# A change to a kernel

A Trainium2 kernel in raw Bass. Each change is traced through the code before it is run; then its result is given, and at the end why.

## The inputs

From the reference program:

~~~python
kernel_name = 'mk_gps_d1_gnn_r8_de25e9'
~~~

The reference program's inputs, by name, type and shape:

~~~text
x: float32 [2500, 256]
src: int32 [80000]
dst: int32 [80000]
L0_gnn_W_l: float32 [256, 256]
L0_gnn_W_r: float32 [256, 256]
L0_gnn_att: float32 [4, 64]
L0_gnn_bias: float32 [256]
L0_gnn_gamma: float32 [256]
L0_gnn_beta: float32 [256]
L0_mix_W_qk: float32 [2, 256, 256]
L0_mix_b_qk: float32 [2, 256]
L0_mix_W_v: float32 [256, 256]
L0_mix_b_v: float32 [256]
L0_mix_gamma: float32 [256]
L0_mix_beta: float32 [256]
L0_ffn_gate_w: float32 [256, 8]
L0_ffn_gate_b: float32 [8]
L0_ffn_w1: float32 [8, 256, 1024]
L0_ffn_b1: float32 [8, 1024]
L0_ffn_w2: float32 [8, 1024, 256]
L0_ffn_b2: float32 [8, 256]
~~~

## The kernel

This version passes the check below. Parts that the changes do not touch are left out, as marked.

~~~python
from contextlib import ExitStack
import concourse.bass as bass
from concourse import mybir
F32 = mybir.dt.float32
BF16 = mybir.dt.bfloat16
I32 = mybir.dt.int32
I16 = mybir.dt.int16
U32 = mybir.dt.uint32
ALU = mybir.AluOpType
ACT = mybir.ActivationFunctionType
AX = mybir.AxisListType
P = 128
NODES, DIM = 2500, 256
# ... lines 14 to 53 left out
CONSTANTS = 20 * 16
# ... lines 55 to 69 left out
def sem_set(nc, ctx, prefix, names):
    sems = {}
    for name in names.split():
        if name[-1] == "*":
            sems[name[:-1]] = [semaphore(nc, ctx, f"{prefix}_{name[:-1]}{i}") for i in range(2)]
        else:
            sems[name] = semaphore(nc, ctx, f"{prefix}_{name}")
    return sems
def semaphore(nc, ctx, name):
    if isinstance(ctx, list):
        ctx.append(nc.alloc_semaphore(name=name))
        return ctx[-1]
    return ctx.enter_context(nc.semaphore(name))
# ... lines 83 to 86 left out
def memory(nc, ctx):
    m = Memory()
    def sb(name, shape, dt=F32):
        return ctx.enter_context(nc.sbuf_tensor(name, shape, dt))
# ... lines 91 to 93 left out
    m.ones = sb("ones", [P, P])
# ... lines 95 to 97 left out
    m.x = sb("x_rows", [P, TILES, DIM])
# ... lines 99 to 102 left out
    m.b_mix = sb("b_mix", [P, DIM])
# ... lines 104 to 111 left out
    m.bank = [ctx.enter_context(nc.psum_tensor(f"bank{i}", [P, 512], F32)) for i in range(8)]
    m.bias = sb("gat_bias", [P, DIM])
    m.gamma = sb("gat_gamma", [P, DIM])
    m.beta = sb("gat_beta", [P, DIM])
    m.gate_w = sb("gate_w", [P, 2, EXPERTS])
    m.gate_b = sb("gate_b", [P, EXPERTS])
    m.constants = ctx.enter_context(nc.semaphore("constants"))
    m.prepared = ctx.enter_context(nc.semaphore("prepared"))
    m.weights_in = [ctx.enter_context(nc.semaphore(f"weights_in{q}")) for q in range(2)]
    m.met = ctx.enter_context(nc.semaphore("met"))
    m.loaded = [ctx.enter_context(nc.semaphore(f"att_loaded{r}")) for r in range(4)]
    m.gathered = [ctx.enter_context(nc.semaphore(f"att_gathered{r}")) for r in range(RING)]
    m.shifted = ctx.enter_context(nc.semaphore("lam_shifted"))
# ... lines 125 to 131 left out
def shared_memory(nc, ctx, m):
    def sb(name, shape, dt=F32):
        return ctx.enter_context(nc.sbuf_tensor(name, shape, dt))
    m.ring = sb("gathered_rows", [P, RING * G, ROW])
    m.cols = sb("lambda_cols", [P, 2, 4])
# ... lines 137 to 160 left out
def back_memory(nc, ctx, m):
    def sb(name, shape, dt=F32):
        return ctx.enter_context(nc.sbuf_tensor(name, shape, dt))
# ... lines 164 to 167 left out
def rstd_pool(pool, out, var, halves):
    return pool.tensor_tensor(out, var, halves, ALU.pow)
def survey(nc, ctx, m, a):
    sb = lambda name, shape, dt=F32: ctx.enter_context(nc.sbuf_tensor(name, shape, dt))
    s = sem_set(nc, m.front, "sur", "ends att blank ones ident tri ids iotas later zeros half var rstd xn aug chain "
                "wa scaled norm fixed endsps passed walkps places shifts gathered fetched links shiftps turned turnps taken linksps tables stored linked "
                "xtps xt right left hi keys rest mid xr xl peak base pair maxps peaks top topps bottom")
    FOURS = TILES // 4
# ... lines 176 to 237 left out
    junk2 = ring_view(m, 1, P, 4, QUADS)
    times = sb("n_times", [P, TILES])
    own = sb("n_own", [P, TILES])
    st = sb("a_st", [P, 2, 4, 6])
    mv = sb("a_mv", [P, TILES, 2])
    ve = sb("a_ve", [P, TILES])
    rs = sb("a_rs", [P, TILES])
    neghalf = sb("a_neghalf", [P, 4])
    rest = sb("a_rest", [P, 2, DIM])
    xl = sb("a_xl", [P, 4, ROW])
    xr3 = sb("a_xr3", [P, RIGHTS, ROW3], BF16)
    mx = sb("l_mx", [P, 2])
    ps_x = [m.bank[0], m.bank[1]]
    ps_l = [m.bank[2], m.bank[3]]
    ps_rk = [m.bank[0], m.bank[1], m.bank[2], m.bank[3]]
    ps_ends = [m.bank[4], m.bank[5]]
    ps_turn = [m.bank[4], m.bank[5]]
    ps_walk = m.bank[6][:, 256:256 + 3 * CHUNKS].rearrange("p (c k) -> p c k", k=3)
    ps_shift = m.bank[6][:, 320:320 + 2 * CHUNKS].rearrange("p (k c) -> p k c", k=2)
    ps_next = m.bank[6][:, 384:384 + CHUNKS]
    ps_base = m.bank[7][0:1, 0:QUADS]
    ps_held = m.bank[7][:, QUADS:2 * QUADS]
    ps_links = m.bank[7][0:4 * CHUNKS, 2 * QUADS:2 * QUADS + P]
    ps_max = m.bank[0][:, 0:2 * P]
    ps_top = m.bank[1][0:1, 0:DIM]
    ps_less = m.bank[6][:, 0:DIM]
    half = 512
    def by_sub(column):
        return column.unsqueeze(2).to_broadcast([P, CHUNKS, P])
    with nc.Block() as block:
        @block.sync
        def _(sp):
            full = TILES - 1
            def load_x(b):
                tiles = range(4 * b, min(4 * b + 4, full))
                sp.dma_start(m.x[:, tiles[0]:tiles[-1] + 1, :],
                             a.x[tiles[0] * P:(tiles[-1] + 1) * P, :].rearrange("(t p) c -> p t c", p=P)).then_inc(fill[b], 16)
            def load_weight(out, w, k):
                for h in range(2):
                    sp.dma_start(out(h), w[h * P:h * P + P, :]).then_inc(weights[k], 16)
            sp.dma_start(ends_i[:, :], a.dst.rearrange("(g e) -> g e", e=P)[:, P - 1:P].rearrange("g e -> e g"),
                         allow_slow_non_contiguous=True).then_inc(s["ends"], 16)
            load_x(0)
            sp.dma_start(att_raw[:, :], a.att.rearrange("h c -> (h c)").partition_broadcast(P)).then_inc(s["att"], 16)
            load_weight(lambda h: w_l[:, h, 0:DIM], a.W_l, 0)
            for b in range(1, FOURS):
                load_x(b)
            sp.wait_ge(s["blank"], 1)
            sp.dma_start(m.x[0:LAST, full, :], a.x[full * P:NODES, :]).then_inc(fill[FOURS - 1], 16)
            load_weight(lambda h: w_rk[:, h, 0, :], a.W_r, 1)
            load_weight(lambda h: w_rk[:, h, 1, :], a.W_qk[1], 1)
            for h in range(2):
                for i, vec in ((3, a.b_qk[1, :]), (0, a.mix_gamma), (1, a.mix_beta), (2, a.b_qk[0, :])):
                    sp.dma_start(m.cols[:, h, i:i + 1], vec[h * P:h * P + P].unsqueeze(1)).then_inc(m.constants, 16)
            sp.dma_start(m.bk_row[:, :], a.b_qk[1, :].unsqueeze(0)).then_inc(m.constants, 16)
            sp.dma_start(m.bv[:, :], a.b_v.partition_broadcast(P)).then_inc(m.constants, 16)
            for t, vec in ((m.bias, a.bias), (m.gamma, a.gamma), (m.beta, a.beta)):
                sp.dma_start(t[:, :], vec.partition_broadcast(P)).then_inc(m.constants, 16)
            for h in range(2):
                sp.dma_start(m.gate_w[:, h, :], a.gate_w[h * P:h * P + P, :]).then_inc(m.constants, 16)
                sp.dma_start(m.w_q[:, h, :], a.W_qk[0, h * P:h * P + P, :]).then_inc(m.constants, 16)
                sp.dma_start(m.w_v[:, h, :], a.W_v[h * P:h * P + P, :]).then_inc(m.constants, 16)
            sp.dma_start(m.gate_b[:, :], a.gate_b.partition_broadcast(P)).then_inc(m.constants, 16)
# ... lines 301 to 326 left out
        @block.gpsimd
        def _(pool):
            def roots(b):
                cols = slice(4 * b, 4 * b + 4)
                pool.wait_ge(s["var"], b + 1)
                rstd_pool(pool, rs[:, cols], ve[:, cols], neghalf[:, :]).then_inc(s["rstd"], 1)
# ... lines 333 to 344 left out
            pool.memset(m.ones[:, :], 1.0).then_inc(s["ones"], 1)
            pool.memset(m.ident[:, :], 0.0).then_inc(s["ones"], 1)
# ... lines 347 to 353 left out
            pool.wait_ge(s["ones"], 2)
# ... lines 355 to 379 left out
            pool.affine_select(out=m.tri[:, :], in_=m.ones[:, :], compare_op=ALU.is_ge, fill=0.0, base=0,
                               pattern=[[1, P]], channel_multiplier=-1).then_inc(s["tri"], 1)
            first_rows()
        @block.vector
        def _(dve):
            ch = Chain(dve, s["chain"], 0)
            def variances(b):
# ... lines 387 to 394 left out
                dve.tensor_scalar(ve[:, 4 * b:4 * b + 4], mv[:, 4 * b:4 * b + 4, 1], LN_EPS, None, ALU.add).then_inc(s["var"], 1)
            def normals(b):
                dve.wait_ge(s["rstd"], b + 1)
# ... lines 398 to 417 left out
            def passes():
                dve.wait_ge(s["iotas"], 3)
                dve.tensor_copy(number[:, :], number_i[:, :]).then_inc(s["chain"], 1)
                dve.tensor_scalar(limit[:, :], number_i[:, :], float(SPAN), None, ALU.mult).then_inc(s["chain"], 1)
                dve.tensor_scalar(hit[:, :, :], turn_i[:, :, :], 0.0, None, ALU.is_equal).then_inc(s["chain"], 1)
                dve.tensor_copy(m.lane[:, :], ids[:, 0:1, 0]).then_inc(s["chain"], 1)
                dve.wait_ge(s["ends"], 16)
                dve.tensor_copy(ends[:, :], ends_i[:, :]).then_inc(s["chain"], 1)
                dve.wait_ge(s["chain"], 4)
                dve.tensor_reduce(turn[:, :], hit[:, :, :], AX.X, ALU.add).then_inc(s["chain"], 1)
                dve.tensor_scalar(quadrant[:, :], m.lane[:, :], float(SPAN), None, ALU.is_ge).then_inc(s["chain"], 1)
                dve.wait_ge(s["chain"], 7)
                dve.tensor_copy(lanes[:, :, :], turn[:, :].unsqueeze(2).to_broadcast([PASSES, G, SPAN])).then_inc(s["chain"], 1)
# ... lines 431 to 475 left out
            def final_rows():
                dve.tensor_scalar(own[:, :], m.lane[:, 0:1].to_broadcast([P, TILES]), float(-P), None, ALU.add).then_inc(s["wa"], 1)
# ... lines 478 to 480 left out
                dve.tensor_scalar(start[:, 0, :], walk[:, 0, :], float(SPAN), None, ALU.mult).then_inc(s["chain"], 1)
                dve.tensor_scalar(start[:, 1, :], walk[:, 2, :], float(LAST_BASE), float(SPAN), ALU.min, ALU.mult).then_inc(s["chain"], 1)
                dve.tensor_scalar(start[:, 2, :], walk[:, 1, :], float(-P), 1.0, ALU.mult, ALU.add).then_inc(s["chain"], 1)
# ... lines 484 to 505 left out
            def source_rows():
                dve.wait_ge(s["fetched"], 16 * CHUNKS)
                dve.tensor_copy(src[:, :, :], src_i[:, :, :]).then_inc(s["turned"], 1)
            def span_offsets():
                dve.tensor_tensor(rel[:, :, :], dst[:, :, :], by_sub(start[:, 0, :]), ALU.subtract).then_inc(s["chain"], 1)
                dve.tensor_tensor(cyc[:, :, :], dst[:, :, :], by_sub(start[:, 2, :]), ALU.add).then_inc(s["chain"], 1)
# ... lines 512 to 518 left out
            def cyclic_lanes():
                dve.wait_ge(s["chain"], ch.n)
                dve.tensor_tensor(cyc[:, :, :], cyc[:, :, :], inside[:, :, :], ALU.mult).then_inc(s["turned"], 1)
                dve.tensor_tensor(rel[:, :, :], dst[:, :, :], by_sub(start[:, 1, :]), ALU.subtract).then_inc(s["chain"], 1)
# ... lines 523 to 527 left out
                dve.tensor_tensor(rows[:, :, 1:P], dst[:, :, 1:P], dst[:, :, 0:P - 1], ALU.not_equal).then_inc(s["chain"], 1)
# ... lines 529 to 531 left out
                dve.tensor_tensor(single[:, :], dst[:, :, 0], dst[:, :, P - 1], ALU.is_equal).then_inc(s["chain"], 1)
                dve.tensor_tensor(same[:, 0, :], ps_shift[:, 0, :], dst[:, :, 0], ALU.is_equal).then_inc(s["chain"], 1)
                dve.tensor_tensor(same[:, 1, :], ps_shift[:, 1, :], walk[:, 0, :], ALU.is_equal).then_inc(s["chain"], 1)
# ... lines 535 to 537 left out
                dve.tensor_scalar(rows[:, :, 1:P], rows[:, :, 1:P], -BIG, None, ALU.mult).then_inc(s["chain"], 1)
# ... lines 539 to 553 left out
                dve.tensor_tensor(links[:, 0, :], single[:, :], join[:, 0:CHUNKS], ALU.mult).then_inc(s["chain"], 1)
                dve.tensor_copy(links[:, 1, :], join[:, 0:CHUNKS]).then_inc(s["chain"], 1)
                ch.n += 2
                ch.step(dve.tensor_scalar(goes_on[:, :], ps_next, inner1[:, 0:1], None, ALU.mult))
                dve.tensor_tensor(links[:, 2, :], single[:, :], goes_on[:, :], ALU.mult).then_inc(s["chain"], 1)
                dve.tensor_copy(links[:, 3, :], goes_on[:, :]).then_inc(s["chain"], 1)
# ... lines 560 to 568 left out
            def key_tops():
                dve.wait_ge(m.constants, CONSTANTS)
                dve.wait_ge(s["maxps"], 1)
                ch.step(dve.tensor_reduce(mx[:, :], ps_max.rearrange("p (h n) -> p h n", h=2), AX.X, ALU.max))
                dve.tensor_tensor(mx[:, :], mx[:, :], m.cols[:, :, 3], ALU.add).then_inc(s["top"], 1)
# ... lines 574 to 629 left out
        @block.tensor
        def _(pe):
            def end_rows():
                pe.wait_ge(s["ones"], 1)
                pe.wait_ge(s["chain"], 5)
                pe.matmul(ps_ends[0][0:PASSES, :], m.ones[0:1, 0:PASSES], ends[:, 0:half], start=True, stop=True)
                pe.matmul(ps_ends[1][0:PASSES, 0:GROUPS - half], m.ones[0:1, 0:PASSES], ends[:, half:GROUPS], start=True, stop=True).then_inc(s["endsps"], 1)
            def walks():
                pe.wait_ge(s["passed"], 2)
                pe.wait_ge(s["pair"], 2)
                for c in range(CHUNKS):
                    cols = slice(c * P, c * P + P)
                    pe.matmul(ps_walk[:, c, 0:2], passed[:, 0, cols], pair[:, :], start=True, stop=True)
                    last = pe.matmul(ps_walk[:, c, 2:3], passed[:, 1, cols], pair[:, 0:1], start=True, stop=True)
# ... lines 644 to 654 left out
            def turn_sources():
                pe.wait_ge(s["turned"], 1)
# ... lines 657 to 659 left out
            def turn_lanes():
                pe.wait_ge(s["turned"], 2)
# ... lines 662 to 697 left out
            def key_tops():
# ... lines 699 to 707 left out
                pe.matmul(ps_less, m.ones[0:1, :], m.bk_row[:, :], start=True, stop=True).then_inc(m.shifted, 1)
# ... lines 709 to 734 left out
        @block.scalar
# ... lines 736 to 770 left out
STORE_LAG = CLOSE_LAG + 4
SHARED = QUADS - WEIGH_LAG
class Quad:
    def __init__(self, turn, slot):
        self.turn, self.slot = turn + slot // RING, slot % RING
        self.k = self.turn * RING + self.slot
        self.at = self.slot % RUN
        self.run = self.turn * 2 + self.slot // RUN
    def ago(self, n):
        return Quad(self.turn, self.slot - n)
    def of(self, n):
        return self.turn * (RING // n) + self.slot // n
    def known(self):
        return isinstance(self.k, int)
    def since(self, first):
        return not self.known() or self.k >= first
    def exists(self):
        return not self.known() or 0 <= self.k < QUADS
def over_quads(eng, body, behind=0):
    for slot in range(RING):
        body(Quad(0, slot))
    with eng.Fori(1, TURNS - 1) as turn:
        for slot in range(RING):
            body(Quad(turn, slot))
    for slot in range(RING + behind):
        body(Quad(TURNS - 1, slot))
def attend(nc, ctx, m, a):
    sb = lambda name, shape, dt=F32: ctx.enter_context(nc.sbuf_tensor(name, shape, dt))
    s = sem_set(nc, m.sems, "att", "init idx sel edges summed relu score lin turned run top ends heads fwd bwd carried drop cols raised tops topped diff rr f fac ex prod selt agg old acc rows* links fixed shares")
    sl = sem_set(nc, m.sems, "lam", "chain less e ctxps ctx wqps wq turnedps turned lamps lam var rstd bn mixps mix rowed x clear")
    loaded, gathered = m.loaded, m.gathered
    stored = [m.sems.enter_context(nc.semaphore(f"att_stored{r}")) for r in range(4)]
    idx = [sb(f"e_idx{q}", [P, SUBS_RUN], I32) for q in range(2)]
    xl = m.ring
    drow, xr = m.drow, m.xr
    sel = sb("e_sel", [P, 2, QUAD_EDGES], BF16)
    edge = sb("e_edge", [P, 2, G, DIM])
    score = sb("e_score", [P, 2, HEADS, SUBS_RUN])
    rows = sb("e_rows", [P, 2, ROWS])
    fwd_link = sb("e_fwd_link", [1, HEADS, SUBS_RUN + 1], BF16)
    bwd_link = sb("e_bwd_link", [1, HEADS, SUBS_RUN], BF16)
    run = sb("e_run", [P, P])
    top = sb("e_top", [P, P])
    raised = sb("e_raised", [P, P])
    tops = sb("e_tops", [P, P])
    heads = sb("e_heads", [1, HEADS, SUBS_RUN + 1])
    fwd = sb("e_fwd", [1, 2, HEADS, SUBS_RUN + 1])
    bwd = sb("e_bwd", [1, P + 1])
    carried = sb("e_carried", [1, 2, HEADS, SUBS_RUN])
    cols = sb("e_cols", [P, 2])
    drop = sb("e_drop", [1, HEADS])
    rr = sb("e_rr", [1, HEADS])
    f = sb("e_f", [1, HEADS])
    diff = sb("e_diff", [P, 2, HEADS, SUBS_RUN])
    prod = sb("e_prod", [P, 2, G, HEADS, HCOLS])
    selt = sb("e_selt", [P, 2, G, P])
    acc = sb("e_acc", [P, 4, HEADS, HCOLS])
    old = sb("e_old", [P, HEADS, HCOLS])
    rz = sb("l_rz", [P, 2])
    lam = sb("l_lam", [P, 2, DIM])
    st = sb("l_st", [P, 2, 6])
    mv = sb("l_mv", [P, 2, 2])
    ve = sb("l_ve", [P, 2])
    rs = sb("l_rs", [P, 2])
    sc = sb("l_sc", [P, 2])
    neghalf = sb("l_neghalf", [P, 2])
    wqt = sb("l_wqt", [P, 2, DIM])
    ctxt, ctx_turned = m.ctxt, m.w_q
    ps_shift = m.bank[6][:, 0:DIM]
    ps_ctx = [m.bank[4][:, 0:DIM + 1], m.bank[5][:, 0:DIM + 1]]
    ps_wide = m.bank[6]
    ps_lam = m.bank[4]
    FOURS = TILES // 4
    ps_edge = [[m.bank[0], m.bank[1]], [m.bank[2], m.bank[3]]]
    ps_agg = [m.bank[4][:, 0:ACC], m.bank[5][:, 0:ACC]]
    ps_turn = m.bank[6][:, 0:P]
    ps_ends = m.bank[6][0:1, P:3 * P]
    ps_cols = m.bank[6][:, 3 * P:3 * P + 2]
    ps_fac = m.bank[6][:, 3 * P + 4:3 * P + 4 + HEADS]
    att_relu = m.bank[7][:, 0:DIM]
    lane_up = m.bank[7][:, DIM:DIM + P]
    back = slice(None, None, -1)
    def flat(t):
        return t.rearrange("p h c -> p (h c)")
    def spread_link(kind, o):
        row = m.links[0:1, kind, bass.ds(o.run * SUBS_RUN, SUBS_RUN)]
        return row.unsqueeze(1).to_broadcast([1, HEADS, SUBS_RUN])
    with nc.Block() as block:
        @block.sync
        def _(sp):
            def load(q):
                r = q.slot % 4
                if q.since(4):
                    sp.wait_ge(s["sel"], q.k - 3)
                    sp.wait_ge(s["edges"], q.k - 3)
                    settle(sp, m)
                base = sp.value_load(m.base[0:1, bass.ds(q.k, 1)], min_val=0, max_val=LAST_BASE)
                sp.dma_start(drow[:, r, :], m.d_rel[bass.ds(q.k * G, G), :].rearrange("g e -> (g e)").partition_broadcast(P)).then_inc(loaded[r], 16)
                sp.dma_start(xr[:, r, :], m.d_xr[bass.ds(base * SPAN, P), :]).then_inc(loaded[r], 16)
            def load_rows(q):
                p = q.slot // RUN
                if q.since(2 * RUN):
                    sp.wait_ge(s["tops"], q.run - 1)
                    settle(sp, m)
                subs = bass.ds(q.run * SUBS_RUN, SUBS_RUN)
                sp.dma_start(rows[:, p, :], m.d_rows[subs, :].unsqueeze(0).to_broadcast([HEADS, SUBS_RUN, ROWS])).then_inc(s["rows"][p], 16)
            def store(q):
                r = q.slot % 4
                sp.wait_ge(s["acc"], q.k + 1)
                settle(sp, m)
                sp.dma_start(m.d_hist[bass.ds(q.k * P, P), :], flat(acc[:, r, :, :])).then_inc(stored[r], 16)
            def reload(b):
                tiles = slice(4 * b, min(4 * b + 4, TILES - 1))
                if b == 0:
                    sp.wait_ge(sl["ctxps"], 1)
                sp.dma_start(m.x[:, tiles, :], a.x[tiles.start * P:tiles.stop * P, :].rearrange("(t p) c -> p t c", p=P)).then_inc(sl["x"], 16)
                if b == FOURS - 1:
                    sp.dma_start(m.x[0:LAST, TILES - 1, :], a.x[(TILES - 1) * P:NODES, :]).then_inc(sl["x"], 16)
            def blank_slots(q):
                sp.wait_ge(sl["clear"], 1)
                settle(sp, m)
                sp.dma_start(m.d_in[bass.ds((q.of(RUN) - 2) * BLANK, BLANK), :].rearrange("(p r) c -> p r c", r=2),
                             m.blank.unsqueeze(1).to_broadcast([BLANK // 2, 2, PACK])).then_inc(m.prepared, 16)
            def quad(q):
                if q.exists():
                    if q.since(4):
                        load(q)
                    if q.at == 0:
                        load_rows(q)
                if not q.known() and q.at == 4:
                    blank_slots(q)
                if q.known() and QUADS <= q.k < QUADS + FOURS:
                    reload(q.k - QUADS)
                if q.since(STORE_LAG):
                    store(q.ago(STORE_LAG))
            over_quads(sp, quad, behind=STORE_LAG)
            sp.wait_ge(m.prepared, 16 * BLANKS)
            for r in range(4):
                sp.wait_ge(stored[r], 16 * (QUADS // 4))
        @block.gpsimd
        def _(pool):
            def quad(q):
                p = q.slot // RUN
                if q.at == 0 and not q.known():
                    pool.wait_ge(s["idx"], q.run - 1)
                if q.known() and q.k < EARLY:
                    return
                for g in range(G):
                    if g % 2 == 0 and q.since(RING):
                        pool.wait_ge(s["prod"], (q.k - RING) * 2 + g // 2 + 1)
                    if g % 2 == 0:
                        settle(pool, m)
                    at = q.at * G + g
                    column = m.idx[:, q.k * G + g:q.k * G + g + 1] if q.known() else idx[p][:, at:at + 1]
                    pool.indirect_dma_start(xl[:, q.slot * G + g, :], None, m.d_xl, bass.IndirectOffsetOnAxis(
                        ap=column, axis=0)).then_inc(gathered[q.slot], 16)
                if q.known() and q.k == RING - 1:
                    pool.wait_ge(sl["var"], 2)
                    rstd_pool(pool, rs[:, :], ve[:, :], neghalf[:, :]).then_inc(sl["rstd"], 1)
            over_quads(pool, quad)
            pool.wait_ge(sl["mix"], 2)
            pool.tensor_tensor(m.b_mix[:, :], m.b_mix[:, :], m.beta[:, :], ALU.add).then_inc(sl["rowed"], 1)
            pool.wait_ge(sl["rowed"], 1)
            pool.wait_ge(sl["x"], 16 * (FOURS + 1))
            for b in range(FOURS):
                four = m.x[:, 4 * b:4 * b + 4, :]
                pool.tensor_tensor(four, four, m.b_mix[:, :].unsqueeze(1).to_broadcast([P, 4, DIM]), ALU.add)
        @block.vector
        def _(dve):
            dve.tensor_copy(att_relu, m.att_relu[:, :]).then_inc(s["fixed"], 1)
            dve.tensor_copy(lane_up, m.lane_up[:, :]).then_inc(s["fixed"], 1)
            dve.memset(fwd_link[:, :, :], -BIG).then_inc(s["init"], 1)
            dve.memset(fwd[:, :, :, :], -BIG).then_inc(s["init"], 1)
            dve.memset(bwd[:, :], -BIG).then_inc(s["init"], 1)
            dve.memset(acc[:, :, :, :], 0.0).then_inc(s["init"], 1)
            dve.memset(neghalf[:, :], -0.5).then_inc(sl["var"], 1)
            dve.wait_ge(s["init"], 4)
            dve.wait_ge(s["fixed"], 2)
            lamed = Chain(dve, sl["chain"], 0)
            def keys_less(b):
                if b == 0:
                    dve.wait_ge(m.shifted, 1)
                keys = m.keys[:, 4 * b:4 * b + 4, :]
                less = dve.tensor_tensor(keys, keys, ps_shift.unsqueeze(1).to_broadcast([P, 4, DIM]), ALU.add)
                if b < FOURS - 1:
                    less.then_inc(sl["less"], 1)
                else:
                    lamed.step(less)
                    dve.tensor_scalar(m.keys[:, TILES - 1, :], m.keys[:, TILES - 1, :], 0.0, None, ALU.min).then_inc(sl["less"], 1)
            def lambda_rows():
                dve.wait_ge(sl["ctx"], 2)
                lamed.step(dve.reciprocal(rz[:, :], ctxt[:, :, DIM]))
                dve.wait_ge(sl["lamps"], 1)
                dve.memset(m.blank, 0.0).then_inc(sl["clear"], 1)
                for half in range(2):
                    lamed.step(dve.scalar_tensor_tensor(out=lam[:, half, :], in0=ps_lam[:, half * DIM:half * DIM + DIM],
                                                        scalar=rz[:, half:half + 1], in1=m.bv, op0=ALU.mult, op1=ALU.add))
                    lamed.step(dve.bn_stats(st[:, half, :], lam[:, half, :]), settled=m)
                    lamed.step(dve.bn_aggr(mv[:, half, :], st[:, half, :]))
                dve.tensor_scalar(ve[:, :], mv[:, :, 1], LN_EPS, None, ALU.add).then_inc(sl["var"], 1)
            def lambda_normal():
                dve.wait_ge(sl["rstd"], 1)
                lamed.step(dve.tensor_tensor(sc[:, :], rs[:, :], m.cols[:, :, 0], ALU.mult))
                for half in range(2):
                    lamed.step(dve.tensor_scalar(lam[:, half, :], lam[:, half, :], mv[:, half, 0:1], sc[:, half:half + 1],
                                                 ALU.subtract, ALU.mult))
                    dve.tensor_scalar(lam[:, half, :], lam[:, half, :], m.cols[:, half, 1:2], None, ALU.add).then_inc(sl["bn"], 1)
# ... lines 978 to 991 left out
            def relus(q):
                b = q.slot % 2
                dve.scalar_tensor_tensor(out=edge[:, b, 0:2, :], in0=ps_edge[b][0][:, :].rearrange("p (g c) -> p g c", g=2), scalar=0.0,
                                         in1=m.att_relu[:, :].unsqueeze(1).to_broadcast([P, 2, DIM]),
                                         op0=ALU.max, op1=ALU.mult).then_inc(s["relu"], 1)
                dve.wait_ge(s["summed"], q.k + 1)
                dve.scalar_tensor_tensor(out=edge[:, b, 2:4, :], in0=edge[:, b, 2:4, :], scalar=0.0,
                                         in1=att_relu.unsqueeze(1).to_broadcast([P, 2, DIM]),
# ... lines 1000 to 1005 left out
            def spread(q):
# ... lines 1007 to 1009 left out
                dve.tensor_tensor(selt[:, b, :, :], lane_up.unsqueeze(1).to_broadcast([P, G, P]),
                                  m.cyclic[:, bass.ds(q.k * G, G)].unsqueeze(2).to_broadcast([P, G, P]),
# ... lines 1012 to 1024 left out
            def share_weights(q):
                b = q.slot % 2
                dve.wait_ge(s["ex"], q.k + 1)
                dve.tensor_tensor(prod[:, b, 2:4, :, 0:HEAD], xl[:, q.slot * G + 2:q.slot * G + 4, 0:DIM].rearrange("p g (h c) -> p g h c", h=HEADS),
                                  prod[:, b, 2:4, :, HEAD:HCOLS].to_broadcast([P, 2, HEADS, HEAD]), ALU.mult).then_inc(s["shares"], 1)
# ... lines 1030 to 1034 left out
            def scan_on(o):
                p = o.slot // RUN
                dve.wait_ge(s["turned"], o.run + 1)
# ... lines 1038 to 1068 left out
            def raise_tops(o):
                p = o.slot // RUN
                dve.wait_ge(s["cols"], 2 * o.run + 1)
                dve.tensor_copy(cols[:, :], ps_cols).then_inc(s["cols"], 1)
                dve.wait_ge(s["cols"], 2 * o.run + 2)
                dve.scalar_tensor_tensor(out=raised[:, :], in0=rows[:, p, PEN:PEN + P], scalar=cols[:, 0:1], in1=top[:, :],
                                         op0=ALU.add, op1=ALU.max).then_inc(s["raised"], 1)
            def raise_more(o):
                p = o.slot // RUN
                dve.wait_ge(s["raised"], o.run + 1)
                dve.scalar_tensor_tensor(out=tops[:, :], in0=rows[:, p, PEN + P:ROWS], scalar=cols[:, 1:2], in1=raised[:, :],
# ... lines 1080 to 1087 left out
            def rescale(o):
# ... lines 1089 to 1091 left out
                dve.scalar_tensor_tensor(out=old[:, :, :], in0=ps_fac.unsqueeze(2).to_broadcast([P, HEADS, HCOLS]), scalar=1.0,
# ... lines 1093 to 1147 left out
        @block.tensor
        def _(pe):
            def contexts(b):
# ... lines 1151 to 1154 left out
                if b == FOURS - 1:
                    last.then_inc(sl["ctxps"], 1)
            def query_weights():
                pe.wait_ge(sl["less"], FOURS)
                for half in range(2):
                    for inn in range(2):
                        last = pe.transpose(ps_wide[:, half * DIM + inn * P:half * DIM + inn * P + P],
                                            m.w_q[:, inn, half * P:half * P + P], m.ident[:, :])
                last.then_inc(sl["wqps"], 1)
            def turn_contexts():
                pe.wait_ge(sl["ctx"], 2)
                pe.wait_ge(sl["wq"], 1)
                for inn in range(2):
                    for half in range(2):
                        last = pe.transpose(ps_wide[:, inn * DIM + half * P:inn * DIM + half * P + P],
                                            ctxt[:, half, inn * P:inn * P + P], m.ident[:, :])
                last.then_inc(sl["turnedps"], 1)
            def lambda_rows():
                pe.wait_ge(sl["turned"], 1)
                for half in range(2):
                    for inn in range(2):
                        last = pe.matmul(ps_lam[:, half * DIM:half * DIM + DIM], ctx_turned[:, inn, half * P:half * P + P], m.w_v[:, inn, :],
                                         start=(inn == 0), stop=(inn == 1))
                last.then_inc(sl["lamps"], 1)
            def mix_weights():
                pe.wait_ge(sl["bn"], 2)
                pe.wait_ge(s["old"], 1)
                for inn in range(2):
                    for half in range(2):
                        last = pe.matmul(ps_wide[:, inn * DIM:inn * DIM + DIM], wqt[:, half, inn * P:inn * P + P], lam[:, half, :],
                                         start=(half == 0), stop=(half == 1))
                last.then_inc(sl["mixps"], 1)
            def mix_row():
                pe.wait_ge(sl["mix"], 1)
                for half in range(2):
                    last = pe.matmul(ps_wide[:, 0:DIM], m.cols[:, half, 2:3].to_broadcast([P, P]), lam[:, half, :], start=(half == 0), stop=(half == 1))
                last.then_inc(sl["mixps"], 1)
            def edges(q):
                r, b = q.slot % 4, q.slot % 2
                pe.wait_ge(loaded[r], (q.of(4) + 1) * 32)
                pe.wait_ge(s["sel"], q.k + 1)
                if q.since(2):
                    pe.wait_ge(s["summed"], q.k - 1)
                    pe.wait_ge(s["relu"], 2 * q.k - 3)
                for g in (2, 3, 0, 1):
                    out = ps_edge[b][g // 2][:, g % 2 * DIM:g % 2 * DIM + DIM]
                    for part in range(3):
                        last = pe.matmul(out, sel[:, b, g * P:g * P + P], xr[:, r, part * DIM:part * DIM + DIM],
                                         start=(part == 0), stop=(part == 2 and g >= 2))
                    if g < 2:
                        if g == 0:
                            pe.wait_ge(gathered[q.slot], (q.turn + 1) * 64)
                        last = pe.matmul(out, m.ident[:, :], xl[:, q.slot * G + g, 0:DIM], start=False, stop=True)
                last.then_inc(s["edges"], 1)
            def turn_scores(o):
                p = o.slot // RUN
                pe.wait_ge(s["lin"], o.run + 1)
                if o.since(RUN):
                    pe.wait_ge(s["diff"], o.run)
                    pe.wait_ge(s["old"], o.run)
                if o.known() and o.k == 0:
                    pe.wait_ge(sl["turned"], 1)
                pe.transpose(ps_turn, flat(score[:, p, :, :]), m.ident[:, :]).then_inc(s["turned"], 1)
            def take_ends(o):
                pe.wait_ge(s["top"], o.run + 1)
# ... lines 1220 to 1223 left out
            def carry_cols(o):
# ... lines 1225 to 1228 left out
                last.then_inc(s["cols"], 1)
# ... lines 1230 to 1238 left out
            def sums(q):
# ... lines 1240 to 1243 left out
                if q.known() and q.k == 0:
                    pe.wait_ge(sl["var"], 2)
# ... lines 1246 to 1251 left out
            def quad(q):
# ... lines 1253 to 1268 left out
                if q.known():
# ... lines 1270 to 1281 left out
                    if q.k == RING - 1:
                        pe.wait_ge(sl["mix"], 2)
                        settle(pe, m)
            over_quads(pe, quad, behind=CLOSE_LAG)
        @block.scalar
        def _(act):
# ... lines 1288 to 1315 left out
            def quad(q):
# ... lines 1317 to 1324 left out
                if q.known() and q.k == CLOSE_LAG + 2:
                    act.wait_ge(sl["mixps"], 1)
                    act.copy(m.w_mix[:, :, :].rearrange("p h d -> p (h d)"), ps_wide[:, :]).then_inc(sl["mix"], 1)
                if q.known() and q.k == CLOSE_LAG + 3:
                    act.wait_ge(sl["mixps"], 2)
                    act.copy(m.b_mix[:, :], ps_wide[:, 0:DIM]).then_inc(sl["mix"], 1)
                if q.since(WEIGH_LAG):
                    weights(q.ago(WEIGH_LAG))
            for b in range(FOURS):
                act.wait_ge(sl["less"], b + 1)
                act.activation(m.keys[:, 4 * b:4 * b + 4, :], m.keys[:, 4 * b:4 * b + 4, :], ACT.Exp).then_inc(sl["e"], 1)
            act.wait_ge(sl["wqps"], 1)
            act.copy(wqt[:, :, :].rearrange("p h d -> p (h d)"), ps_wide[:, :]).then_inc(sl["wq"], 1)
            act.wait_ge(sl["ctxps"], 1)
            for half in range(2):
                act.copy(ctxt[:, half, :], ps_ctx[half]).then_inc(sl["ctx"], 1)
            act.wait_ge(sl["turnedps"], 1)
            act.copy(ctx_turned.rearrange("p h d -> p (h d)"), ps_wide[:, :]).then_inc(sl["turned"], 1)
            act.wait_ge(s["init"], 4)
            over_quads(act, quad, behind=WEIGH_LAG)
def node_update(nc, ctx, m, a):
    sb = lambda name, shape, dt=F32: ctx.enter_context(nc.sbuf_tensor(name, shape, dt))
    s = sem_set(nc, m.sems, "upd", "init row den share out neg_part low_e mixps hid joined stats1 aggr1 var1 rstd1 turned x1 stats2 aggr2 var2 rstd2 shift norm normps normt logits gex gexed oh posps gate_chain packed placed kept scattered")
    fetched = [m.sems.enter_context(nc.semaphore(f"upd_fetched{b}")) for b in range(TILES // 4)]
    bias, gamma, gate_w, gate_b = m.bias, m.gamma, m.gate_w, m.gate_b
    FOURS = TILES // 4
# ... lines 1351 to 1362 left out
    shift = sb("u_shift", [P, TILES])
    neghalf = sb("u_neghalf", [P, 4])
    pack = sb("u_pack", [P, TILES, PACK])
    norms = pack[:, :, 0:DIM]
    x1 = pack[:, :, HEAD_COLS:PACK]
    normt = sb("u_normt", [P, 2, DIM])
    mx = sb("u_mx", [P, TILES])
    lg = sb("u_lg", [P, TILES, EXPERTS])
    ex = sb("u_ex", [P, TILES, EXPERTS])
    tot = sb("u_tot", [P, TILES])
    best = sb("u_best", [P, TILES])
    which = sb("u_which", [P, TILES])
    hot = sb("u_hot", [P, TILES, EXPERTS])
    before = sb("u_before", [P, TILES + 1, EXPERTS])
    pos = sb("u_pos", [P, TILES, EXPERTS])
    posr = sb("u_posr", [P, TILES])
    dropped = sb("u_dropped", [P, TILES])
    at = sb("u_at", [P, TILES])
    place_all = sb("u_place_all", [P, TILES], I32)
    ps_mix = [[m.bank[0], m.bank[1]], [m.bank[2], m.bank[3]]]
    ps_t = [m.bank[4], m.bank[5]]
    ps_log = m.bank[6][:, 0:TILES * EXPERTS]
    ps_pos = m.bank[7][:, 0:TILES * EXPERTS]
    def flat(t):
        return t[:, :, :].rearrange("p a b -> p (a b)")
    def four(row):
        return row[:, :].unsqueeze(1).to_broadcast([P, 4, DIM])
    def mix(n):
        return ps_mix[n // 4 % 2][n % 4 // 2][:, n % 2 * DIM:n % 2 * DIM + DIM]
    with nc.Block() as block:
        @block.sync
        def _(sp):
            for b in range(FOURS):
                sp.wait_ge(fetched[b], 64)
            for e in range(2):
                load_expert(sp, m, a, e, e)
            for b in range(FOURS):
                sp.wait_ge(s["x1"], 4 * b + 4)
                if b < FOURS - 1:
                    sp.dma_start(a.out[4 * b * P:(4 * b + 4) * P, :].rearrange("(t p) c -> p t c", p=P), x1[:, 4 * b:4 * b + 4, :]).then_inc(s["kept"], 16)
            full = TILES - 1
            sp.dma_start(a.out[4 * (FOURS - 1) * P:full * P, :].rearrange("(t p) c -> p t c", p=P), x1[:, 4 * (FOURS - 1):full, :]).then_inc(s["kept"], 16)
            sp.dma_start(a.out[full * P:NODES, :], x1[0:LAST, full, :]).then_inc(s["kept"], 16)
            sp.wait_ge(s["kept"], 16 * (FOURS + 1))
        @block.gpsimd
        def _(pool):
            def dispatch(b):
                pool.wait_ge(s["packed"], b + 3)
                pool.wait_ge(s["placed"], b + 1)
                pool.wait_ge(s["norm"], 4 * b + 4)
                for n in range(4 * b, 4 * b + 4):
                    pool.indirect_dma_start(m.d_in, bass.IndirectOffsetOnAxis(ap=place_all[:, n:n + 1], axis=0),
                                            pack[:, n, :], None, bounds_check=TRASH - 1, oob_is_err=False).then_inc(s["scattered"], 16)
            pool.memset(neghalf[:, :], -0.5).then_inc(s["init"], 1)
            pool.memset(before[:, 0:1, :], 0.0).then_inc(s["init"], 1)
            pool.memset(pack[:, :, DIM + 2:HEAD_COLS], 0.0).then_inc(s["packed"], 1)
            def fetch(b):
                for n in range(4 * b, 4 * b + 4):
# ... lines 1421 to 1425 left out
            def roots(b, var, ve, rs, done):
                cols = slice(4 * b, 4 * b + 4)
                pool.wait_ge(s[var], b + 1)
                rstd_pool(pool, rs[:, cols], ve[:, cols], neghalf[:, :]).then_inc(s[done], 1)
# ... lines 1430 to 1444 left out
        @block.scalar
# ... lines 1446 to 1474 left out
        @block.vector
        def _(dve):
            dve.wait_ge(m.constants, CONSTANTS)
# ... lines 1478 to 1480 left out
            experts_row = m.expert_row[:, :].unsqueeze(1).to_broadcast([P, 4, EXPERTS])
            def each(t, tiles):
                return t[:, tiles].unsqueeze(2).to_broadcast([P, 4, EXPERTS])
            def logits(b):
# ... lines 1485 to 1487 left out
                ch.step(dve.tensor_tensor(lg[:, tiles, :], log, gate_b[:, :].unsqueeze(1).to_broadcast([P, 4, EXPERTS]), ALU.add))
# ... lines 1489 to 1521 left out
            def mean_rows(b):
# ... lines 1523 to 1531 left out
                dve.tensor_tensor(out[:, q, :, :].rearrange("p n (h c) -> p (n h) c", h=HEADS), sums[:, :, 0:HEAD],
                                  den[:, q, :].unsqueeze(2).to_broadcast([P, 4 * HEADS, HEAD]), ALU.mult).then_inc(s["share"], 1)
                dve.wait_ge(s["share"], b + 1)
                dve.tensor_tensor(out[:, q, :, :], out[:, q, :, :], four(bias), ALU.add).then_inc(s["out"], 1)
# ... lines 1536 to 1549 left out
            def residual(b):
                q, tiles = b % 2, slice(4 * b, 4 * b + 4)
                for i in range(4):
                    n = 4 * b + i
                    dve.scalar_tensor_tensor(out=hid[:, q, i, :], in0=hid[:, q, i, :], scalar=mv1[:, n, 0:1], in1=gamma[:, :],
                                             op0=ALU.subtract, op1=ALU.mult).then_inc(s["turned"], 1)
                dve.wait_ge(s["rstd1"], b + 1)
                dve.wait_ge(s["mixps"], 4 * b + 4)
                for i in range(4):
                    n = 4 * b + i
                    dve.wait_ge(s["turned"], n + 1)
                    dve.scalar_tensor_tensor(out=x1[:, n, :], in0=hid[:, q, i, :], scalar=rs1[:, n:n + 1], in1=mix(n),
# ... lines 1562 to 1572 left out
                dve.wait_ge(s["rstd2"], b + 1)
                dve.scalar_tensor_tensor(out=shift[:, tiles], in0=mv2[:, tiles, 0], scalar=-1.0, in1=rs2[:, tiles],
                                         op0=ALU.mult, op1=ALU.mult).then_inc(s["shift"], 1)
            for b in range(FOURS + 5):
                if 3 <= b < FOURS + 3:
                    shifts(b - 3)
                if 4 <= b < FOURS + 4:
                    logits(b - 4)
                if 5 <= b:
                    places(b - 5)
                if b < FOURS:
                    mean_rows(b)
                if 1 <= b < FOURS + 1:
                    hidden(b - 1)
                if 2 <= b < FOURS + 2:
                    residual(b - 2)
                if 1 <= b < FOURS + 1:
                    first_stats(b - 1)
                if 4 <= b < FOURS + 4:
                    choose(b - 4)
        @block.tensor
        def _(pe):
            pe.wait_ge(m.constants, CONSTANTS)
            def mixes(b):
                if b >= 2:
                    pe.wait_ge(s["x1"], 4 * b - 4)
                for n in range(4 * b, 4 * b + 4):
                    for half in range(2):
                        pe.matmul(mix(n), m.xnt[:, n, half * P:half * P + P], m.w_mix[:, half, :], start=(half == 0), stop=False)
                    pe.matmul(mix(n), m.ident[:, :], m.x[:, n, :], start=False, stop=True).then_inc(s["mixps"], 1)
            def gates(n):
                pe.wait_ge(s["normt"], n + 1)
                log = ps_log[:, n * EXPERTS:n * EXPERTS + EXPERTS]
                for half in range(2):
                    last = pe.matmul(log, normt[:, n % 2, half * P:half * P + P], gate_w[:, half, :], start=(half == 0), stop=(half == 1))
                last.then_inc(s["logits"], 1)
            def turns_of(b):
                for n in range(4 * b, 4 * b + 4):
                    pe.wait_ge(s["norm"], n + 1)
                    if n >= 2:
                        pe.wait_ge(s["normt"], n - 1)
                    for half in range(2):
                        last = pe.transpose(ps_t[n % 2][:, half * P:half * P + P], norms[:, n, half * P:half * P + P], m.ident[:, :])
                    last.then_inc(s["normps"], 1)
                    if n % 4 == 1 and b >= 1:
                        pe.wait_ge(s["gex"], b)
                    if n % 4:
                        gates(n - 1)
                gates(4 * b + 3)
            def positions(b):
                tiles = slice(4 * b, 4 * b + 4)
                pe.wait_ge(s["oh"], b + 1)
                if b >= 1:
                    pe.wait_ge(s["placed"], b)
                out = ps_pos[:, 4 * b * EXPERTS:(4 * b + 4) * EXPERTS]
                pe.matmul(out, m.tri[:, :], hot[:, tiles, :].rearrange("p n e -> p (n e)"), start=True, stop=False)
                pe.matmul(out, m.ones[:, :], before[:, tiles, :].rearrange("p n e -> p (n e)"), start=False, stop=True).then_inc(s["posps"], 1)
            for b in range(FOURS + 4):
                if 3 <= b < FOURS + 3:
                    turns_of(b - 3)
                if b < FOURS:
                    mixes(b)
                if 4 <= b:
                    positions(b - 4)
def load_expert(sp, m, a, e, q):
    one = bass.ds(e, 1)
    sp.dma_start(m.w1[:, q, :, :], a.w1[one].rearrange("e (c p) f -> p (e c) f", p=P)).then_inc(m.weights_in[q], 16)
    sp.dma_start(m.w2[:, q, :, :], a.w2[one].rearrange("e (c p) d -> p (e c) d", p=P)).then_inc(m.weights_in[q], 16)
    sp.dma_start(m.b1[:, q, :], a.b1[one].rearrange("e (c p) -> p (e c)", p=P), allow_slow_non_contiguous=True).then_inc(m.weights_in[q], 16)
    sp.dma_start(m.b2[:, q, :], a.b2[one].rearrange("e (c p) -> p (e c)", p=P), allow_slow_non_contiguous=True).then_inc(m.weights_in[q], 16)
def experts(nc, ctx, m, a):
    sb = lambda name, shape, dt=F32: ctx.enter_context(nc.sbuf_tensor(name, shape, dt))
    s = sem_set(nc, m.sems, "exp", "blank index rowst rowsb up hid down y yt shared tested mended out stored*")
    w1, w2, b1, b2 = m.w1, m.w2, m.b1, m.b2
    spare = [t[:, :, :].rearrange("p n c -> p (n c)")[:, 0:8 * PACK].rearrange("p (q j c) -> p q j c", q=2, j=4) for t in (m.xn, m.xnt)]
    rows = [spare[r // 2][:, r % 2, :, :] for r in range(4)]
    landed = [m.sems.enter_context(nc.semaphore(f"exp_rows{r}")) for r in range(4)]
    token = sb("f_token", [P, 2, 4])
    index = sb("f_index", [P, 2, 4], I32)
    rowst = sb("f_rowst", [P, 2, 2, CAP])
    hid = sb("f_hid", [P, FCH, CAP])
    yt = sb("f_yt", [P, 2, 4 * CT])
    ys = sb("f_ys", [P, 4, DIM])
    bad = sb("f_bad", [P, 3, 4, DIM], I32)
    subst = sb("f_subst", [P, 3, 2, DIM])
    out = sb("f_out", [P, 2, 4, DIM])
    HUGE = 3.4028234663852886e38
    WL = 16 * 4
    with nc.Block() as block:
        @block.sync
        def _(sp):
            def load_rows(e):
                if e >= 4:
                    sp.wait_ge(s["out"], (e - 3) * 2)
                for j in range(4):
                    lo = e * CAP + j * CT
                    sp.dma_start(rows[e % 4][0:CT, j, :], m.d_in[lo:lo + CT, :]).then_inc(landed[e % 4], 16)
            for e in range(4):
                load_rows(e)
            for e in range(2, EXPERTS):
                sp.wait_ge(s["y"], (e - 1) * 2)
                load_expert(sp, m, a, e, e % 2)
                if e + 2 < EXPERTS:
                    load_rows(e + 2)
            for q in range(2):
                sp.wait_ge(s["stored"][q], 64 * (EXPERTS // 2))
        @block.gpsimd
        def _(pool):
            pool.memset(yt[:, :, CAP:4 * CT], 0.0).then_inc(s["blank"], 1)
            for i, value in enumerate((0.0, 1e4, -1e4)):
                pool.memset(subst[:, i, :, :], value).then_inc(s["blank"], 1)
            for e in range(EXPERTS):
                q = e % 2
                pool.wait_ge(s["index"], 2 * e + 2)
                for j, n in enumerate(CTS):
                    if j % 2 == 0:
                        pool.wait_ge(s["out"], 2 * e + j // 2 + 1)
                    pool.indirect_dma_start(a.out, bass.IndirectOffsetOnAxis(ap=index[0:n, q, j:j + 1], axis=0), out[0:n, q, j, :], None,
                                            bounds_check=NODES - 1, oob_is_err=False).then_inc(s["stored"][q], 16)
        @block.tensor
# ... lines 1693 to 1742 left out
        @block.scalar
# ... lines 1744 to 1762 left out
        @block.vector
        def _(dve):
# ... lines 1765 to 1774 left out
            def results(e, i):
# ... lines 1776 to 1780 left out
                dve.tensor_tensor(one, m.bank[6 + i][0:CT, :].rearrange("p (j c) -> p j c", j=2),
                                  rows[e % 4][0:CT, two, DIM + 1:DIM + 2].to_broadcast([CT, 2, DIM]), ALU.mult).then_inc(s["shared"], 1)
# ... lines 1783 to 1807 left out
def graph_block(nc, x, src, dst, W_l, W_r, att, bias, gamma, beta, W_qk, b_qk, W_v, b_v, mix_gamma, mix_beta,
# ... lines 1809 to 1811 left out
    a.W_l, a.W_r, a.att, a.bias, a.gamma, a.beta = W_l, W_r, att, bias, gamma, beta
    a.W_qk, a.b_qk, a.W_v, a.b_v, a.mix_gamma, a.mix_beta = W_qk, b_qk, W_v, b_v, mix_gamma, mix_beta
    a.gate_w, a.gate_b, a.w1, a.b1, a.w2, a.b2 = gate_w, gate_b, w1, b1, w2, b2
    with ExitStack() as whole:
        m = memory(nc, whole)
        m.sems = whole
# ... lines 1818 to 1831 left out
def kernel(**inputs):
# ... lines 1833 to 1838 left out
    for name in _INS:
        a = _np.ascontiguousarray(inputs[name])
        arrays[f"in_{name}_dram"] = a
        args.append(nc.dram_tensor(f"in_{name}_dram", a.shape, _mybir.dt.from_np(a.dtype), kind="ExternalInput").ap())
    args.append(nc.dram_tensor("out_0_dram", (NODES, DIM), F32, kind="ExternalOutput").ap())
# ... lines 1844 to 1846 left out
~~~

## The check

Each version is built for the chip and then run in the instruction-level simulator with its race detector on. The run must end, and the outputs must be finite and agree with the reference within bounds. A version can fail by a data race, a semaphore race, a deadlock, NaN or inf, wrong values, a read of memory that it has not written, or a refusal by the build. The simulator fills memory that was never written with NaN and refuses most reads of bytes that still belong to an earlier tile.

## Change 1, to the kernel above

~~~diff
--- before.py
+++ after.py
@@ -264,7 +264,7 @@
     half = 512
     def by_sub(column):
         return column.unsqueeze(2).to_broadcast([P, CHUNKS, P])
-    with nc.Block() as block:
+    with nc.Block(no_gpsimd_drain=True) as block:
         @block.sync
         def _(sp):
             full = TILES - 1
@@ -855,7 +855,7 @@
     def spread_link(kind, o):
         row = m.links[0:1, kind, bass.ds(o.run * SUBS_RUN, SUBS_RUN)]
         return row.unsqueeze(1).to_broadcast([1, HEADS, SUBS_RUN])
-    with nc.Block() as block:
+    with nc.Block(no_gpsimd_drain=True) as block:
         @block.sync
         def _(sp):
             def load(q):
@@ -1389,7 +1389,7 @@
         return row[:, :].unsqueeze(1).to_broadcast([P, 4, DIM])
     def mix(n):
         return ps_mix[n // 4 % 2][n % 4 // 2][:, n % 2 * DIM:n % 2 * DIM + DIM]
-    with nc.Block() as block:
+    with nc.Block(no_gpsimd_drain=True) as block:
         @block.sync
         def _(sp):
             for b in range(FOURS):
@@ -1658,7 +1658,7 @@
     out = sb("f_out", [P, 2, 4, DIM])
     HUGE = 3.4028234663852886e38
     WL = 16 * 4
-    with nc.Block() as block:
+    with nc.Block(no_gpsimd_drain=True) as block:
         @block.sync
         def _(sp):
             def load_rows(e):
~~~

### Trace

1. The diff has four hunks, each adding `no_gpsimd_drain=True`.
   - Hunk 1, `survey`: the end of the first block.
   - Hunk 2, `attend`: the end of the block whose Pool stream gathers into `m.ring` and ends on `m.x`.
   - Hunk 3, `node_update`: the end of the block whose Pool stream scatters into `m.d_in`.
   - Hunk 4, `experts`: the end of the block whose Pool stream scatters into `a.out`.
   No shape, bank, index, named semaphore or count changes. The drain of Pool at each block's end is what the argument's name removes.

2. What does a drain supply? The Trainium skill's PSUM page says that a sequencer-only instruction waits for earlier engine instructions to be dispatched, not completed, and that an increment on a drain is the standalone completion signal. Pool work still in flight at a block's end therefore needs a wait or an explicit drain that covers it if another engine uses its result later. The code that ends a block is not printed.

3. Hunk 1. Could survey's Pool work be consumed late? `m.ones` and `m.ident` increment `s["ones"]`, and PE waits for at least 1 before the first use of `m.ones`. `m.tri` increments `s["tri"]` once. Its reader is `positions` in `node_update`, two blocks later, which waits on `oh` and `placed`, not `tri`. After `m.tri`, Pool runs `first_rows()`, whose body is left out. In `attend`, the printed Pool work waits on `s["prod"]`, `sl["var"]` and `sl["mix"]`, so `m.tri` is far older than its reader in time. A formal wait on `tri` by another engine is not printed. This place stays open but secondary.

4. Hunk 2, gathers. Each gather increments `gathered[q.slot]` by 16, four per quad, giving 64. PE waits for `(q.turn + 1) * 64`: 64 in turn 0, 128 in turn 1 and 64 * TURNS in the last turn. The full counts cover completion, so the gather data that `edges` uses does not depend on the end drain.

5. Hunk 2, the tail. Pool waits for `sl["mix"]` at 2, adds `m.beta` into `m.b_mix` with `.then_inc(sl["rowed"], 1)`, then waits for `rowed` at 1 and `sl["x"]` at `16 * (FOURS + 1)`. SP supplies FOURS reloads plus the last-tile load, so that count agrees. The loop then runs `pool.tensor_tensor(four, four, ...)` on tiles 0 to 3 for b=0. TILES is 20, because 2500 rows need 20 tiles of 128, so b=2 covers 8 to 11 and b=4 covers 16 to 19. None of the five adds has a `then_inc`.

6. Who reads `m.x` next? In `node_update`, PE waits for `m.constants`, and `mixes(b)` runs `pe.matmul(mix(n), m.ident[:, :], m.x[:, n, :], start=False, stop=True)`. For b=0 and b=1 it has no wait inside; from b=2 it waits for `x1` at `4 * b - 4`, which Vector increments. `m.constants` was filled by survey's loads and says nothing about these adds. Does an `x1` wait cover the last trip? In `residual`, Vector waits for `rstd1`, which Pool increments after the five adds, before the `x1` instructions, so from b=2 the `x1` wait covers them. Each matmul at tiles 0 to 7, in `mixes(0)` and `mixes(1)`, reads bytes Pool wrote without a completion signal.

7. Does Pool's own order help? Its first instructions in `node_update` are memsets of `neghalf` and `before`, whose increments are `init`, and `pack`, whose increment is `packed`. The GPSIMD page of the Trainium skill states that each core goes on to the next Pool instruction while others may still write the previous output. More directly, PE waits on none of these before `mixes(0)`. Only the end of the attend block stood between the adds and the matmuls of `mixes(0)` and `mixes(1)`.

8. Hunk 3. Scatters increment `s["scattered"]` by 16 each. `experts` has SP read `m.d_in` at once for e=0 to 3 without waiting on it. Pool's closing lines are left out, so whether it waits for 16 * TILES there is undecided.

9. Hunk 4. The scatters into `a.out` increment `stored[q]`. Four per expert over EXPERTS/2 experts gives `64 * (EXPERTS // 2)`, and SP waits for exactly that on both q. This place closes on completion counts.

10. Weighing. Data gathered for `edges` and the final stores are covered by full counts. The uncovered access is the `m.x` add at the attend tail: a Pool write with no increment, read by PE in the next block. If the block end still holds a barrier, it proves dispatch rather than completion once Pool's drain is gone. The race detector should meet this as unordered write and read of `m.x`, ahead of any wrong value. The remaining doubt is whether the unseen block exit keeps another wait for Pool to finish. The forecast is a data race.

Verdict before the run: it fails with a data race (chance of passing: 36 in 100).

### Result

The version failed with a data race.

~~~text
RaceCondition: Single-core race (core 0)
READ(x_rows) without proper synchronization with prior op WRITE(x_rows) which is Pool instruction #752, but this READ is only synchronized with Pool instructions through #751.
Prior Instruction I-3613 :  PL TensorTensor wait:S[lam_x]>=96 out=[dt.float32@x_rows_set:[[5120, 128], [1, 1024]]] in=[dt.float32@x_rows_set:[[5120, 128], [1, 1024]], dt.float32@b_mix_set:[[256, 128], [0, 4], [1, 256]]] op=AluOpType.add 
Current Instruction I-8704 :  PE Matmult out=[dt.float32@bank0_set:[[512, 128], [1, 256]]] in=[dt.float32@x_rows_set:[[5120, 128], [1, 256]], dt.float32@ident_set:[[128, 128], [1, 128]]] start_tensor_calc=False stop_tensor_calc=True tile_size=(128, 128) tile_position=(0, 0)  update:S[upd_mixps]++1
~~~

## Trying a fix

Steps 5 and 6 found this. Pool #752 is I-3613, the b=0 add, waiting `lam_x` at 96 = 16 * (FOURS + 1); I-8704 is a `mixes` matmul updating `upd_mixps`. Ordering stops at #751, so the fix gives all five adds counted increments and adds a Pool wait before the block ends.

~~~diff
--- before.py
+++ after.py
@@ -935,5 +935,6 @@
             for b in range(FOURS):
                 four = m.x[:, 4 * b:4 * b + 4, :]
-                pool.tensor_tensor(four, four, m.b_mix[:, :].unsqueeze(1).to_broadcast([P, 4, DIM]), ALU.add)
+                pool.tensor_tensor(four, four, m.b_mix[:, :].unsqueeze(1).to_broadcast([P, 4, DIM]), ALU.add).then_inc(sl["rowed"], 1)
+            pool.wait_ge(sl["rowed"], 1 + FOURS)
         @block.vector
         def _(dve):
~~~

The `b_mix` add leaves `rowed` at 1 and five adds raise it to 1 + FOURS = 6, so Pool reaches the block end only after every `m.x` write has completed. The new increments come after Pool's own wait for 1, so that wait cannot race with them. No space is added. The remaining risk is a second fault in `node_update` or `experts`, chiefly the `m.d_in` scatters, whose closing wait is likely but not printed. Chance of passing: 86 in 100.

The patched version passed the check.

The run confirms that the counted wait in `attend` orders the adds before PE's reads, with all four `no_gpsimd_drain=True` arguments kept; the patched version was not run on a chip. The patch cures the fault. PE gets no new wait, so the order also rests on the engines meeting at the block's end, in code that is not printed. Whether an increment on the last add alone, with a wait for 2, would have been enough was not run; the patch only shows that counting all five is. What it gives up is Pool reaching its block end before the adds complete. No run tested a hunk alone, and the forecast's likely closing wait for the `m.d_in` scatters was a guess at left-out lines.

## Why change 1 failed

By the Trainium skill's PSUM and GPSIMD pages, a later sequencer step does not prove that an engine instruction has completed; a drain does, and so does a wait on the instruction's own semaphore. Before the change, Pool's drain at the end of `attend` covered the adds. By those pages a chip could read tiles before the adds land, so it would likely be harmed too (not run).

The trace in hindsight. The forecast was right. Steps 5 and 6 decided it, and they hold for tiles 0 to 7, which `mixes(0)` and `mixes(1)` read. The failed run settles step 10's doubt about the unseen block exit: whatever remains there does not complete Pool's adds for PE. Steps 3 and 8 rested on left-out lines (`first_rows()`, Pool's closing lines in `node_update`). The patched version keeps the drain out of all four blocks and passed, so the check found no race on `m.tri` or `m.d_in` either; which lines order the `m.d_in` scatters is not printed.

To carry over. When a change removes the Pool drain at a block's end, list the Pool instructions whose completion no wait covers, and check whether another engine, or Pool itself, reads or overwrites their output, or overwrites their input, in a later block. An increment that nothing waits for covers nothing.
